# A change to a kernel

A Trainium2 kernel in Tile. Each change is traced through the code before it is run; then its result is given, and at the end why.

## The inputs

The reference program's inputs, by name, type and shape:

~~~text
x: float32 [8, 56, 56, 192]
L0_conv_p_w: float32 [576, 192]
L0_conv_p_b: float32 [576]
L0_conv_q_w: float32 [576, 192]
L0_conv_q_b: float32 [576]
L0_conv_v_w: float32 [576, 192]
L0_conv_v_b: float32 [576]
L0_conv_o_w: float32 [192, 576]
L0_conv_o_b: float32 [192]
L0_conv_slope: float32 [1, 576]
L0_conv_t1_w0: float32 [32, 1]
L0_conv_t1_b0: float32 [32]
L0_conv_t1_ws: float32 [3, 32, 32]
L0_conv_t1_bs: float32 [3, 32]
L0_conv_t1_wo: float32 [576, 32]
L0_conv_t1_bo: float32 [576]
L0_conv_t2_w0: float32 [32, 1]
L0_conv_t2_b0: float32 [32]
L0_conv_t2_ws: float32 [3, 32, 32]
L0_conv_t2_bs: float32 [3, 32]
L0_conv_t2_wo: float32 [576, 32]
L0_conv_t2_bo: float32 [576]
L1_conv_p_w: float32 [576, 192]
L1_conv_p_b: float32 [576]
L1_conv_q_w: float32 [576, 192]
L1_conv_q_b: float32 [576]
L1_conv_v_w: float32 [576, 192]
L1_conv_v_b: float32 [576]
L1_conv_o_w: float32 [192, 576]
L1_conv_o_b: float32 [192]
L1_conv_slope: float32 [1, 576]
L1_conv_t1_w0: float32 [32, 1]
L1_conv_t1_b0: float32 [32]
L1_conv_t1_ws: float32 [3, 32, 32]
L1_conv_t1_bs: float32 [3, 32]
L1_conv_t1_wo: float32 [576, 32]
L1_conv_t1_bo: float32 [576]
L1_conv_t2_w0: float32 [32, 1]
L1_conv_t2_b0: float32 [32]
L1_conv_t2_ws: float32 [3, 32, 32]
L1_conv_t2_bs: float32 [3, 32]
L1_conv_t2_wo: float32 [576, 32]
L1_conv_t2_bo: float32 [576]
L2_conv_dw_kernel: float32 [7, 7, 1, 192]
L2_conv_dw_bias: float32 [192]
L2_conv_ln_gamma: float32 [192]
L2_conv_ln_beta: float32 [192]
L2_conv_w0: float32 [192, 768]
L2_conv_b0: float32 [768]
L2_conv_w1: float32 [768, 192]
L2_conv_b1: float32 [192]
L2_conv_gamma: float32 [192]
L3_conv_Wq: float32 [192, 192]
L3_conv_Wk: float32 [192, 192]
L3_conv_Wv: float32 [192, 192]
L3_conv_Wfc: float32 [192, 192]
L3_conv_bfc: float32 [192]
L3_conv_pos_embedding: float32 [13, 13]
~~~

## The kernel

This version passes the check below. Parts that the changes do not touch are left out, as marked.

~~~python
import math
from contextlib import ExitStack
import numpy as np
import concourse.bacc as bacc
import concourse.bass as bass
import concourse.tile as tile
from concourse import mybir
from concourse.bass_utils import run_bass_kernel_spmd
from concourse.masks import make_identity
F32 = mybir.dt.float32
AF = mybir.ActivationFunctionType
ALU = mybir.AluOpType
AX = mybir.AxisListType
PSUM = bass.MemoryType.PSUM
DRAM = bass.MemoryType.DRAM
B, H, W, C = 8, 56, 56, 192
T = H * W
CH = 96
TT = 448
NT = T // TT
D1 = 576
DC = 64
BC = 32
NB = D1 // BC
GN_EPS = 1e-5
def view(ap, offset, dims):
    return bass.AP(ap.tensor, ap.offset + offset, [ap.ap[0], *dims])
def chunked(ap):
    return ap.rearrange("(k p) t -> p k t", p=CH)
class Net:
    def __init__(self, ctx, tc, dram, inputs):
        self.tc, self.nc, self.dram, self.inp = tc, tc.nc, dram, inputs
        nc = self.nc
# ... lines 34 to 68 stand in the diff
        )
    def pair_gn_tile(self, name):
        return self.const.tile([128, B // 2, 3, 2], F32, name=name)
    def pair_gn_finish(self, pool, psum, st, gn, j, bufs):
        nc = self.nc
        mv = pool.tile([128, 3, 2], F32, name="gn_mv", bufs=2)
        for k in range(3):
            nc.vector.bn_aggr(mv[:, k, :], st[:, k].rearrange("p t s -> p (t s)"))
        def grouped(v):
            ps = psum.tile([128, TT], F32, name="pp", bufs=bufs)
            for m, o, i, n in (
                (0, 0, 0, 2), (1, 0, 2, 1), (2, 1, 2, 1), (3, 2, 2, 1), (4, 2, 0, 1), (5, 2, 1, 1)
            ):
                nc.tensor.matmul(
                    ps[:, o : o + n],
                    self.pmat[:, m, :],
                    v[:, i : i + n],
                    start=m == 0,
                    stop=m == 5,
                )
            return ps[:, :3]
        mean = pool.tile([128, 3], F32, name="gn_mean", bufs=2)
        nc.vector.tensor_copy(mean, grouped(mv[:, :, 0]))
        dev = pool.tile([128, 3], F32, name="gn_dev", bufs=2)
        nc.vector.tensor_sub(dev, mv[:, :, 0], mean)
        nc.vector.tensor_mul(dev, dev, dev)
        nc.vector.tensor_add(dev, dev, mv[:, :, 1])
        std = pool.tile([128, 3], F32, name="gn_std", bufs=2)
        nc.scalar.activation(std, grouped(dev), AF.Sqrt, bias=self.gneps)
        nc.vector.reciprocal(gn[:, j, :, 0], std)
        nc.vector.scalar_tensor_tensor(
            gn[:, j, :, 1], mean, -1.0, gn[:, j, :, 0], ALU.mult, ALU.mult
        )
    def load_pair(self, to, xs, j, tok):
        for s in range(2):
            self.nc.sync.dma_start(to[:, s, :], xs[j + 4 * s][0:128, tok])
            self.nc.sync.dma_start(to[64 * s : 64 * s + 64, 2, :], xs[j + 4 * s][128:C, tok])
    def store_pair(self, xs, j, tok, of):
        for s in range(2):
            self.nc.gpsimd.dma_start(xs[j + 4 * s][0:128, tok], of[:, s, :])
            self.nc.gpsimd.dma_start(xs[j + 4 * s][128:C, tok], of[64 * s : 64 * s + 64, 2, :])
    def decay_tables(self, L):
        nc, tc, inp = self.nc, self.tc, self.inp
        tables = [self.dram.tile([D1, 112], F32, name=f"{L}_tab{d}") for d in range(2)]
        with tc.tile_pool(name="tab", bufs=2) as p, tc.tile_pool(
            name="tab_ps", bufs=2, space=PSUM
        ) as ps:
# ... lines 116 to 118 left out
            for c in range(5):
# ... lines 120 to 127 left out
                while n < 64:
# ... lines 129 to 132 left out
                    if n < 64:
                        sq = p.tile([128, 1], F32, name="sl")
# ... lines 135 to 137 left out
            for d in range(2):
                t = f"{L}_t{d + 1}"
                w0 = p.tile([32, 2], F32, name="w0")
# ... lines 141 to 144 left out
                bs = p.tile([32, 3], F32, name="bs")
# ... lines 146 to 175 left out
        tables = []
        with tc.tile_pool(name="gs", bufs=2) as p, tc.tile_pool(
            name="gs_ps", bufs=2, space=PSUM
        ) as ps:
            xbs = []
            for j in range(B // 2):
                xb = p.tile([128, 3, T], F32, name="xb", bufs=4)
# ... lines 183 to 185 left out
                st = p.tile([128, 3, NT, 6], F32, name="st")
# ... lines 187 to 194 left out
        nc, tc, inp = self.nc, self.tc, self.inp
        GT = 512
        with tc.tile_pool(name="qv", bufs=2) as p, tc.tile_pool(
            name="qv_ps", bufs=2, space=PSUM
        ) as ps:
            w = p.tile([128, 2, 2 * D1], F32, name="w", bufs=1)
            nc.sync.dma_start(w, inp[f"{L}_qv"])
            bias = p.tile([128, 2 * D1], F32, name="bias", bufs=1)
# ... lines 203 to 219 left out
                pp = ps.tile([128, B, 256], F32, name="pp")
# ... lines 221 to 294 left out
    def tno_toeplitz(self, mats, qv, o):
        nc, tc = self.nc, self.tc
        PR, PH = H // 2, H // 4
        with tc.tile_pool(name="tz", bufs=2) as p, tc.tile_pool(
            name="tz_ps", bufs=2, space=PSUM
        ) as ps:
            def load(n):
# ... lines 302 to 306 left out
                for r, eng in ((0, nc.sync), (1, nc.gpsimd)):
                    rows = slice(64 * r, 64 * r + 56)
# ... lines 309 to 311 left out
            def along(q, tm, ot, g):
                pt = ps.tile([128, 2, 512], F32, name="pt")
                for j in range(4):
                    c = 4 * g + j
                    for s in range(2):
                        for r in range(2):
                            rows = slice(64 * r, 64 * r + 56)
# ... lines 319 to 325 left out
                nc.scalar.copy(
                    view(ot, 4 * g, [[112 * BC, 2], [BC, 112], [1, 4]]),
                    view(pt, 0, [[512, 2], [1, 112], [112, 4]]),
                )
            def turned(d, ot, s, half, r, i0, n):
                pz = ps.tile([128, 8, 128], F32, name="pz")
                for i in range(n):
                    at = ((r * PH + i0 + i) * B + 4 * half) * BC
                    nc.tensor.transpose(pz[:, i, :120], ot[:120, at : at + 128], self.ident[:120, :120])
                u = H - 1 - r - 2 * i0
                if d == 0:
                    to = view(s, u * W, [[-2 * W, n], [-PR * W, 2], [1, W]])
                    nc.vector.tensor_copy(to, view(pz, 0, [[128, n], [64, 2], [1, 56]]))
                else:
                    to = view(s, u, [[W, H], [-PR, 2], [-2, n]])
                    nc.vector.tensor_add(to, to, view(pz, 0, [[1, 56], [64, 2], [128, n]]))
            UNITS = [
                (half, r, i0, n) for half in range(2) for r in range(2) for i0, n in ((0, 8), (8, 6))
            ]
            pending = None
            loaded = [load(0), load(1)]
            for n in range(2 * NB + 1):
                ot = None
                if n < 2 * NB:
                    q, tm = loaded.pop(0)
                    if n + 2 < 2 * NB:
                        loaded.append(load(n + 2))
                    ot = p.tile([128, PR * B * BC], F32, name="ot")
                    if n % 2 == 0:
                        s = [p.tile([128, T], F32, name="s", bufs=3) for half in range(2)]
                for u in range(8):
                    if ot is not None:
                        along(q, tm, ot, u)
                    if pending is not None:
                        blk, d, was, to = pending
                        half, *rows = UNITS[u]
                        turned(d, was, to[half], half, *rows)
                        if d == 1 and u % 4 == 3:
                            for b in range(4):
                                nc.gpsimd.dma_start(
                                    o[4 * half + b][blk * BC : (blk + 1) * BC, :],
                                    to[half][32 * b : 32 * b + 32, :],
# ... lines 368 to 374 stand in the diff
        ) as ps:
            pw = p.tile([128, 2, D1], F32, name="pw", bufs=1)
            nc.sync.dma_start(pw, inp[f"{L}_pw"])
            pb = p.tile([128, 5], F32, name="pb", bufs=1)
            nc.sync.dma_start(pb, inp[f"{L}_pb"])
            ow = p.tile([128, 5, C], F32, name="ow", bufs=1)
            nc.sync.dma_start(ow, inp[f"{L}_ow"])
            ob = p.tile([128, 2], F32, name="ob", bufs=1)
            nc.sync.dma_start(ob, inp[f"{L}_ob"])
            HALF = [slice(0, 64), slice(64, 128)]
            def gate(j, t):
                tok = slice(t * TT, (t + 1) * TT)
                x = p.tile([128, 3, TT], F32, name="x", bufs=3)
                self.load_pair(x, xs, j, tok)
                s = p.tile([128, 9, TT], F32, name="s", bufs=3)
                for b in range(2):
                    of = o[j + 4 * b]
                    nc.sync.dma_start(
                        s[:, 4 * b : 4 * b + 4, :], of[0:512, tok].rearrange("(c p) t -> p c t", p=128)
                    )
                    nc.sync.dma_start(s[HALF[b], 8, :], of[512:D1, tok])
                xn = p.tile([128, 3, TT], F32, name="xn")
                for k in range(3):
                    nc.vector.tensor_scalar(
                        xn[:, k, :], x[:, k, :], gn[:, j, k, 0:1], gn[:, j, k, 1:2], ALU.mult, ALU.add
                    )
                g = p.tile([128, 9, TT], F32, name="g")
                def gated(pp, part, bias):
                    pg = p.tile([128, TT], F32, name="pg", bufs=4)
                    nc.scalar.activation(pg, pp, AF.Silu, bias=bias)
                    nc.vector.tensor_mul(g[:, part, :], pg, s[:, part, :])
                new = lambda: ps.tile([128, TT], F32, name="pp", bufs=5)
                for flip, cs in enumerate(((0, 1), (2, 3))):
                    pps = {(c, b): new() for c in cs for b in range(2)}
                    for part in (1, 0) if flip else (0, 1):
                        for c in cs:
                            for b in range(2):
                                rows = HALF[b] if part else slice(0, 128)
# ... lines 413 to 419 left out
                    for c in cs:
                        for b in range(2):
                            gated(pps[c, b], 4 * b + c, pb[:, c : c + 1])
                pp = new()
                for part in range(2):
                    for b in range(2):
                        rows = HALF[b] if part else slice(0, 128)
                        nc.tensor.matmul(
                            pp[HALF[b]],
                            pw[rows, part, 512:D1],
                            xn[rows, 2 if part else b, :],
                            start=part == 0,
                            stop=part == 1,
                        )
                gated(pp, 8, pb[:, 4:5])
                return j, t, x, g
            def project(j, t, x, g, st):
                y = p.tile([128, 3, TT], F32, name="y", bufs=3)
                po = [ps.tile([128, TT], F32, name=f"po{k}", bufs=1) for k in range(3)]
                for b in range(2):
                    for c in range(4):
                        nc.tensor.matmul(
                            po[b], ow[:, c, 0:128], g[:, 4 * b + c, :], start=c == 0, stop=False
                        )
                for b in range(2):
                    nc.tensor.matmul(po[b], ow[HALF[b], 4, 0:128], g[HALF[b], 8, :], start=False, stop=True)
                for b in range(2):
                    nc.tensor.matmul(
                        po[2][HALF[b]], ow[HALF[b], 4, 128:C], g[HALF[b], 8, :], start=True, stop=False
                    )
                for c in range(4):
                    for b in range(2):
                        nc.tensor.matmul(
                            po[2][HALF[b]], ow[:, c, 128:C], g[:, 4 * b + c, :], start=False, stop=c == 3
                        )
                for k in range(3):
                    nc.vector.scalar_tensor_tensor(
                        y[:, k, :], po[k], ob[:, k // 2 : k // 2 + 1], x[:, k, :], ALU.add, ALU.add
                    )
                    nc.vector.bn_stats(st[:, k, t, :], y[:, k, :])
# ... lines 460 to 470 stand in the diff
                for t in range(NT):
                    now = (*gate(j, t), st)
                    if pending is not None:
# ... lines 474 to 646 stand in the diff
        HR = HT * 6
        WR = 49
        NG = 3
        with tc.tile_pool(name="at", bufs=2) as p, tc.tile_pool(
            name="at_ps", bufs=4, space=PSUM
# ... lines 652 to 657 stand in the diff
                nc.sync.dma_start(w, chunked(inp[f"{L}_{n}"]))
                ws.append(w)
            wfc = one("wfc", [128, 6, C])
            for i in range(4):
                nc.sync.dma_start(
                    wfc[32 * i : 32 * i + 32], inp[f"{L}_Wfc"].rearrange("(j p) e -> p j e", p=32)
                )
            bfc = one("bfc", [CH, 2])
            nc.sync.dma_start(bfc, inp[f"{L}_bfc"])
            pos = one("pos", [128, WR])
            nc.sync.dma_start(pos, inp[f"{L}_pos"])
            bias = one("bias", [128, 3, 8, WR])
            nc.sync.dma_start(bias, inp["masks"])
            flat = bias.rearrange("p v n k -> p (v n) k")
            nc.vector.tensor_add(flat, flat, view(pos, 0, [[0, 24], [1, WR]]))
            NE = 5
            ering = []
            for i in range(NE):
                e = one(f"e{i}", [128, 2, 8, 64])
                nc.gpsimd.memset(e, 0.0)
                ering.append(e)
            count = [0]
            def project(b, hh):
                raw = p.tile([CH, 2, 4, 7, W], F32, name="raw", bufs=3)
                for i in range(4):
                    r = 14 * i + 7 * hh + 3
                    for a, n in ((0, 7),) if r + 7 <= H else ((0, H - r), (H - r, 7 - H + r)):
                        at = (r + a) % H * W
                        nc.sync.dma_start(
                            raw[:, :, i, a : a + n, :].rearrange("p k h w -> p k (h w)"),
                            chunked(xs[b])[:, :, at : at + n * W],
                        )
                xr = p.tile([CH, 2, 4 * 7, W], F32, name="xr", bufs=1)
                rw = raw.rearrange("p k i h w -> p k (i h) w")
                for k in range(2):
                    for c, n, c2 in ((3, 53, 0), (0, 3, 53)):
                        to, of = xr[:, k, :, c2 : c2 + n], rw[:, k, :, c : c + n]
                        if k == 0:
                            self.gn_apply(to, of, gn, b, k)
# ... lines 697 to 703 left out
                for i in range(4):
# ... lines 705 to 721 left out
                    for par in range(2):
                        for q0, n in ((0, 48), (48, 1)):
                            of = bass.AP(
# ... lines 725 to 828 left out
            def out(b, hh, raw, ot):
                oj = ot.rearrange("p (t j) -> p t j", j=6)
                for k in range(2):
# ... lines 832 to 842 left out
                    for i in range(4):
                        for c, n, c2 in ((0, 53, 3), (53, 3, 0)):
                            to = raw[:, k, i, :, c2 : c2 + n]
                            of = fs[i // 2][:CH, i % 2, :HT].rearrange("p (h w) -> p h w", w=W)
# ... lines 847 to 849 left out
                for i in range(4):
                    r = 14 * i + 7 * hh + 3
                    for a, n in ((0, 7),) if r + 7 <= H else ((0, H - r), (H - r, 7 - H + r)):
                        at = (r + a) % H * W
# ... lines 854 to 865 left out
            now = None
            while now is None:
                now = step(gen)
            late = None
            for n, (b, hh) in enumerate(units):
                raw, v, qf, kf = now
                gen = project(*units[n + 1]) if n + 1 < len(units) else None
                now = None
                ot = p.tile([128, HR], F32, name="ot")
                pending = None
                for g in range(NG):
# ... lines 877 to 880 left out
                    if gen is not None and now is None:
                        now = step(gen)
                    if pending is not None:
                        weighted(*pending)
                    pending = (g, es, v, ot)
                while gen is not None and now is None:
                    now = step(gen)
                weighted(*pending)
                late = (b, hh, raw, ot)
            out(*late)
def toeplitz_scratch(dram, L):
    qv = dram.tile([NB, T, BC * B], F32, name=f"{L}_prod")
    mats = [dram.tile([NB, 56, BC * 64], F32, name=f"{L}_mat{d}") for d in range(2)]
    return qv, acts(dram, f"{L}_sum", (D1, T)), mats
def acts(dram, name, shape=(C, T)):
    return [dram.tile(list(shape), F32, name=f"{name}_{b}") for b in range(B)]
def _col5(v):
    return np.concatenate([v, np.zeros(64, v.dtype)]).reshape(5, 128).T
def tno_arrays(L, g):
    a = {}
    lay = lambda n: np.stack([g(f"q_{n}").T, g(f"v_{n}").T], -2).reshape(-1, 2, D1 // DC, DC)
    flat = lambda v: v.swapaxes(1, 2).reshape(-1, 2 * D1)
    twice = lambda v: np.stack([v[:128], np.concatenate([v[128:], v[128:]])], 1)
    a[f"{L}_qv"] = twice(flat(lay("w")))
    a[f"{L}_qvb"] = np.broadcast_to(flat(lay("b")), (128, 2 * D1))
    a[f"{L}_pw"] = twice(g("p_w").T)
    pb = g("p_b")
    a[f"{L}_pb"] = np.stack([*pb[:512].reshape(4, 128), np.concatenate([pb[512:], pb[512:]])], 1)
    ow = g("o_w").T
    a[f"{L}_ow"] = np.stack([*ow[:512].reshape(4, 128, C), np.concatenate([ow[512:], ow[512:]])], 1)
    a[f"{L}_ob"] = twice(g("o_b")[:, None])[:, :, 0]
    a[f"{L}_slope"] = g("slope").reshape(D1, 1)
    for t in ("t1", "t2"):
        a[f"{L}_{t}_w0"] = g(f"{t}_w0")
        a[f"{L}_{t}_b0"] = g(f"{t}_b0").reshape(32, 1)
        a[f"{L}_{t}_ws"] = g(f"{t}_ws").transpose(2, 0, 1)
        a[f"{L}_{t}_bs"] = g(f"{t}_bs").T
        a[f"{L}_{t}_wo"] = g(f"{t}_wo").T
# ... lines 919 to 936 stand in the diff
    a[f"{L}_bfc"] = g("bfc").reshape(2, CH).T
    at = np.arange(49)
    by = at[None] // 7 - at[:, None] // 7 + 6, at[None] % 7 - at[:, None] % 7 + 6
    pos = np.zeros((128, 49), np.float32)
    pos[0:49] = pos[64:113] = g("pos_embedding")[by]
    a[f"{L}_pos"] = pos
    return a
def masks():
    off = np.float32(-1e30)
    at = np.arange(49)
    parted = lambda late: np.where(late[:, None] == late[None], np.float32(0.0), off)
    lower, right = parted(at // 7 >= 4), parted(at % 7 >= 4)
    m = np.zeros((128, 3, 8, 49), np.float32)
    m[0:49, 1, 7] = right
# ... lines 951 to 967 stand in the diff
        parts[i][1][:, None] // 6 == parts[o][1] // 6
    )
# ... lines 970 to 978 stand in the diff
def kernel(**inputs):
    g = lambda L: lambda n: np.asarray(inputs[f"{L}_conv_{n}"])
    x = np.asarray(inputs["x"])
    arrays = {
        "x": x.transpose(0, 3, 1, 2).reshape(B, C, T),
        **const_arrays(),
        **tno_arrays("L0", g("L0")),
        **tno_arrays("L1", g("L1")),
        **convnext_arrays("L2", g("L2")),
        **attention_arrays("L3", g("L3")),
    }
    arrays = {f"in_{n}": np.ascontiguousarray(a) for n, a in arrays.items()}
    nc = bacc.Bacc("TRN2", target_bir_lowering=False, num_devices=1)
    inp = {
        n[3:]: nc.dram_tensor(n, a.shape, F32, kind="ExternalInput").ap() for n, a in arrays.items()
    }
    out = nc.dram_tensor("out", (B, C, T), F32, kind="ExternalOutput").ap()
# ... lines 996 to 1011 stand in the diff
~~~

## The check

Each version is built for the chip and then run in the instruction-level simulator with its race detector on. The run must end, and the outputs must be finite and agree with the reference within bounds. A version can fail by a data race, a semaphore race, a deadlock, NaN or inf, wrong values, a read of memory that it has not written, or a refusal by the build. The simulator fills memory that was never written with NaN and refuses most reads of bytes that still belong to an earlier tile. Tile gives a tile its slot at its first write; tiles of one tag take their slots in the order in which the code first writes them, while other ready work may be reordered; a deadlock over slots is found when the kernel is built. The race detector takes semaphore waits and drains, with what follows from them, as order. Queue order serves between TensorE's matmuls and transposes, except in the row-tile case below; on another engine it does not order a compute instruction's write after an earlier compute instruction's read, whatever the distance. It also counts as data races, when nothing orders them, two engines on one PSUM bank and 32-partition quadrant, reads included; two matmuls from different row tiles of one tiling mode into one bank and quadrant; and two Pool instructions in which different Q7 cores both read or both write the same 16 partitions, the cores being counted from each operand's start partition. A wait on an engine's compute instruction covers its earlier compute instructions. Most reads of SBUF or PSUM bytes last written under another tensor's name are refused, padding included.

## Change 1, to the kernel above

~~~diff
--- before.py
+++ after.py
@@ -34,35 +34,10 @@
         self.const = ctx.enter_context(tc.tile_pool(name="const", bufs=1))
         self.ident = self.const.tile([128, 128], F32, name="ident")
         make_identity(nc, self.ident)
-        self.gmat = self.const.tile([CH, CH], F32, name="gmat")
-        nc.sync.dma_start(self.gmat, inputs["gmat"])
         self.pmat = self.const.tile([128, 6, 128], F32, name="pmat")
         nc.sync.dma_start(self.pmat, inputs["pmat"])
         self.gneps = self.const.tile([128, 1], F32, name="gneps")
         nc.gpsimd.memset(self.gneps, GN_EPS)
-    def gn_tile(self, name):
-        return self.const.tile([CH, 2, B, 2], F32, name=name)
-    def gn_finish(self, pool, psum, st, gn, b):
-        nc = self.nc
-        mv = pool.tile([CH, 2, 2], F32, name="gn_mv", bufs=2)
-        for k in range(2):
-            nc.vector.bn_aggr(mv[:, k, :], st[:, k].rearrange("p t s -> p (t s)"))
-        ps = psum.tile([CH, 2, 2], F32, name="gn_ps", bufs=1)
-        nc.tensor.matmul(ps[:, 0, :], self.gmat, mv[:, :, 0], start=True, stop=True)
-        mean = pool.tile([CH, 2], F32, name="gn_mean", bufs=2)
-        nc.vector.tensor_copy(mean, ps[:, 0, :])
-        dev = pool.tile([CH, 2], F32, name="gn_dev", bufs=2)
-        nc.vector.tensor_sub(dev, mv[:, :, 0], mean)
-        nc.vector.tensor_mul(dev, dev, dev)
-        nc.vector.tensor_add(dev, dev, mv[:, :, 1])
-        ps2 = psum.tile([CH, 2, 2], F32, name="gn_ps", bufs=1)
-        nc.tensor.matmul(ps2[:, 0, :], self.gmat, dev, start=True, stop=True)
-        std = pool.tile([CH, 2], F32, name="gn_std", bufs=2)
-        nc.scalar.activation(std, ps2[:, 0, :], AF.Sqrt, bias=self.gneps[:CH])
-        nc.vector.reciprocal(gn[:, :, b, 0], std)
-        nc.vector.scalar_tensor_tensor(
-            gn[:, :, b, 1], mean, -1.0, gn[:, :, b, 0], ALU.mult, ALU.mult
-        )
     def gn_apply(self, out, x, gn, b, k):
         self.nc.vector.tensor_scalar(
             out, x, gn[:, k, b, 0:1], gn[:, k, b, 1:2], ALU.mult, ALU.add
@@ -368,7 +343,7 @@
                                 )
                 if ot is not None:
                     pending = (n // 2, n % 2, ot, s)
-    def tno_out(self, L, xs, gn, o, ys, gn_next, gnd):
+    def tno_out(self, L, xs, gn, o, ys, gn_next):
         nc, tc, inp = self.nc, self.tc, self.inp
         with tc.tile_pool(name="to", bufs=2) as p, tc.tile_pool(
             name="to_ps", bufs=2, space=PSUM
@@ -460,11 +435,6 @@
                 self.store_pair(ys, j, slice(t * TT, (t + 1) * TT), y)
                 if t == NT - 1:
                     self.pair_gn_finish(p, ps, st, gn_next, j, 5)
-                    if gnd is not None:
-                        for b in range(2):
-                            at = (j + 4 * b) * C
-                            nc.gpsimd.dma_start(gnd[at : at + 128, :], gn_next[:, j, b, :])
-                            nc.gpsimd.dma_start(gnd[at + 128 : at + C, :], gn_next[HALF[b], j, 2, :])
             pending = None
             for j in range(B // 2):
                 st = p.tile([128, 3, NT, 6], F32, name="st")
@@ -474,173 +444,225 @@
                         project(*pending)
                     pending = now
             project(*pending)
-    def tno(self, L, xs, gn, ys, gn_next, tables, gnd=None):
+    def tno(self, L, xs, gn, ys, gn_next, tables):
         qv, o, mats = toeplitz_scratch(self.dram, L)
         self.tno_qv(L, xs, gn, qv, tables, mats)
         self.tno_toeplitz(mats, qv, o)
-        self.tno_out(L, xs, gn, o, ys, gn_next, gnd)
-    def convnext(self, L, xs, gnd, ys, gn_next):
+        self.tno_out(L, xs, gn, o, ys, gn_next)
+    def convnext(self, L, xs, gn, ys, gn_next, gnd):
         nc, tc, inp = self.nc, self.tc, self.inp
-        PADW = W + 6
-        VROWS = 5
-        with tc.tile_pool(name="cn", bufs=2) as p, tc.tile_pool(
-            name="cn_ps", bufs=2, space=PSUM
-        ) as ps:
-            one = lambda name, shape: p.tile(shape, F32, name=name, bufs=1)
-            dwk = one("dwk", [128, 3, 49])
-            nc.sync.dma_start(dwk, inp[f"{L}_dwk"])
-            vec = one("vec", [128, 3, 3])
-            nc.sync.dma_start(vec, inp[f"{L}_vec"])
-            lnm = one("lnm", [128, 6, 128])
-            nc.sync.dma_start(lnm, inp["lnm"])
-            w0 = one("w0", [128, 4, 768])
-            nc.sync.dma_start(w0, inp[f"{L}_w0"].rearrange("v p e -> p v e"))
+        PR = H // 2
+        PO = PR + 1
+        HALF = [slice(0, 64), slice(64, 128)]
+        with ExitStack() as outer:
+            p0 = outer.enter_context(tc.tile_pool(name="cn", bufs=1))
+            one = lambda name, shape: p0.tile(shape, F32, name=name)
+            w0 = one("w0", [128, 2, 768])
+            nc.sync.dma_start(w0, inp[f"{L}_w0"])
             b0 = one("b0", [128, 6])
             nc.sync.dma_start(b0, inp[f"{L}_b0"])
             w1 = one("w1", [128, 6, C])
             nc.sync.dma_start(w1, inp[f"{L}_w1"].rearrange("(c p) e -> p c e", p=128))
-            bg = one("bg", [CH, 2, 2])
-            nc.sync.dma_start(bg, inp[f"{L}_bg"])
+            vec = one("vec", [128, 2, 4])
+            nc.sync.dma_start(vec, inp[f"{L}_vec"])
+            nc.vector.tensor_mul(vec[:, :, 3:4], vec[:, :, 3:4], vec[:, :, 2:3])
+            dwb = one("dwb", [112, C])
+            nc.sync.dma_start(dwb, inp[f"{L}_dwb"])
             eps = one("eps", [128, 1])
             nc.gpsimd.memset(eps, 1e-6)
-            diag = one("diag", [128, 3, 49 - 7 * VROWS, 128])
-            for t in range(3):
-                for i in range(7 * VROWS, 49):
-                    nc.gpsimd.tensor_scalar(
-                        diag[:, t, i - 7 * VROWS, :], self.ident, dwk[:, t, i : i + 1], 0.0, ALU.mult, ALU.add
-                    )
-            xps = []
-            for i in range(2):
-                xp = one(f"xp{i}", [128, PADW, PADW])
-                nc.gpsimd.memset(xp, 0.0)
-                xps.append(xp)
-            mean_of = (((0, 0), (1, 1)), ((2, 0), (3, 1), (4, 2)), ((5, 1), (0, 2)))
-            def conv(pair, t, scsh):
-                xp = xps[(pair * 3 + t) % 2]
-                for hh in range(2):
-                    b, r = divmod((pair * 3 + t) * 128, C)
-                    x = p.tile([128, 28, 56], F32, name="x")
-                    n = min(128, C - r)
-                    tok = slice(hh * 1568, (hh + 1) * 1568)
-                    flat = x.rearrange("p h w -> p (h w)")
-                    nc.sync.dma_start(flat[:n], xs[b][r : r + n, tok])
-                    if n < 128:
-                        nc.sync.dma_start(flat[n:], xs[b + 1][0 : 128 - n, tok])
-                    nc.vector.tensor_scalar(
-                        xp[:, 3 + 28 * hh : 31 + 28 * hh, 3:59],
-                        x,
-                        scsh[:, t, 0:1],
-                        scsh[:, t, 1:2],
-                        ALU.mult,
-                        ALU.add,
-                    )
-                acc = p.tile([128, 56, 56], F32, name="acc", bufs=5)
-                for i in range(7 * VROWS):
-                    win = xp[:, i // 7 : i // 7 + 56, i % 7 : i % 7 + 56]
-                    if i == 0:
-                        nc.vector.tensor_scalar(
-                            acc, win, dwk[:, t, 0:1], vec[:, t, 0:1], ALU.mult, ALU.add
+            y = one("y", [112, PO, 2, 2 * C])
+            def conv(j0):
+                with tc.tile_pool(name="cv", bufs=2) as p, tc.tile_pool(
+                    name="cv_ps", bufs=2, space=PSUM
+                ) as ps:
+                    def tokens(part):
+                        n = 1 if part else 2
+                        xts = [p.tile([112, PO, DC, 4], F32, name="xt") for i in range(n)]
+                        for xt in xts:
+                            nc.gpsimd.memset(xt[:, 0], 0.0)
+                        for t in range(NT):
+                            tok = slice(t * TT, (t + 1) * TT)
+                            x = p.tile([128, 4, TT], F32, name="x", bufs=3)
+                            for j in range(2):
+                                for s in range(2):
+                                    b = j0 + j + 4 * s
+                                    if part:
+                                        nc.sync.dma_start(x[HALF[s], j, :], xs[b][128:C, tok])
+                                    else:
+                                        nc.sync.dma_start(x[:, 2 * j + s, :], xs[b][0:128, tok])
+                            for i in range(2 * n):
+                                j, k = (i, 2) if part else (i // 2, i % 2)
+                                nc.scalar.activation(
+                                    x[:, i, :],
+                                    x[:, i, :],
+                                    AF.Identity,
+                                    bias=gn[:, j0 + j, k, 1:2],
+                                    scale=gn[:, j0 + j, k, 0:1],
+                                )
+                            for i in range(0, 4, 2):
+                                pt = ps.tile([112, 2, 512], F32, name="pt")
+                                for r in range(2):
+                                    for k in range(2 * n):
+                                        nc.tensor.transpose(
+                                            pt[:, r, k * 128 : (k + 1) * 128],
+                                            x[:, k, (i + r) * 112 : (i + r + 1) * 112],
+                                            self.ident,
+                                        )
+                                for k, xt in enumerate(xts):
+                                    to = xt[:, 4 * t + i + 1 : 4 * t + i + 3]
+                                    of = view(pt, 64 * k, [[512, 2], [1, DC], [64 * n, 4]])
+                                    if k:
+                                        nc.scalar.copy(to, of)
+                                    else:
+                                        nc.vector.tensor_copy(to, of)
+                        return xts
+                    def block(c0, xt):
+                        for g in range(0, DC, 8):
+                            pc = ps.tile([112, 8, 128], F32, name="pc")
+                            for i in range(8):
+                                c = c0 + g + i
+                                if i % 4 == 0:
+                                    cm = p.tile([128, 4, 4, 112], F32, name="cm", bufs=4)
+                                    nc.sync.dma_start(
+                                        cm.rearrange("p c k w -> p (c k w)"), inp[f"{L}_cm"][c // 4]
+                                    )
+                                for n, k in enumerate((1, 2, 0, 3)):
+                                    m0, m1 = 2 if k == 0 else 0, min(PO, PR + 2 - k)
+                                    nc.tensor.matmul(
+                                        pc[:, i, 4 * m0 : 4 * m1],
+                                        cm[:112, i % 4, k, :],
+                                        xt[:, m0 - 1 + k : m1 - 1 + k, g + i, :],
+                                        start=n == 0 and i % 4 == 0,
+                                        stop=n == 3 and i % 4 == 3,
+                                    )
+                            c = c0 + g
+                            gap, at = (64, c) if c >= 128 else (256, c)
+                            nc.vector.tensor_add(
+                                view(y, at, [[2 * C, 2 * PO], [gap, 2], [1, 8]]),
+                                view(pc, 0, [[2, 2 * PO], [1, 2], [128, 8]]),
+                                view(dwb, c, [[0, 2 * PO], [0, 2], [1, 8]]),
+                            )
+                    xa = tokens(0)
+                    block(0, xa[0])
+                    xb = tokens(1)
+                    block(64, xa[1])
+                    block(128, xb[0])
+            def mlp(j0):
+                with tc.tile_pool(name="ml", bufs=2) as p, tc.tile_pool(
+                    name="ml_ps", bufs=1, space=PSUM
+                ) as ps:
+                    mv = p.tile([112, PO, 4, 2], F32, name="mv", bufs=1)
+                    rstd = p.tile([112, PO, 4], F32, name="rstd", bufs=1)
+                    ych = y.rearrange("p m j c -> p m (j c)")
+                    def stats(m0, m1):
+                        for m in range(m0, m1):
+                            for b in range(4):
+                                st = p.tile([112, 6], F32, name="ln_st", bufs=4)
+                                nc.vector.bn_stats(st, ych[:, m, b * C : (b + 1) * C])
+                                nc.vector.bn_aggr(mv[:, m, b, :], st)
+                        nc.scalar.activation(
+                            rstd[:, m0:m1, :], mv[:, m0:m1, :, 1], AF.Sqrt, bias=eps[:112]
                         )
-                    else:
-                        nc.vector.scalar_tensor_tensor(
-                            acc, win, dwk[:, t, i : i + 1], acc, ALU.mult, ALU.add
-                        )
-                for r in range(NT):
-                    pc = ps.tile([128, 8, 56], F32, name="pc")
-                    for i in range(7 * VROWS, 49):
-                        dy, dx = divmod(i, 7)
-                        nc.tensor.matmul(
-                            pc,
-                            diag[:, t, i - 7 * VROWS, :],
-                            xp[:, 8 * r + dy : 8 * r + dy + 8, dx : dx + 56],
-                            start=i == 7 * VROWS,
-                            stop=i == 48,
-                        )
-                    rows = acc[:, 8 * r : 8 * r + 8, :]
-                    nc.vector.tensor_add(rows, rows, pc)
-                return acc.rearrange("p h w -> p (h w)")
-            def channel_means(o, tiles):
-                pm = ps.tile([128, TT], F32, name="pm")
-                for i, (m, j) in enumerate(mean_of[o]):
-                    nc.tensor.matmul(
-                        pm, lnm[:, m, :], tiles[j], start=i == 0, stop=i == len(mean_of[o]) - 1
-                    )
-                return pm
-            def layer_norm(accs, r):
-                ys = [a[:, r * TT : (r + 1) * TT] for a in accs]
-                yc = []
-                for o in range(3):
-                    c = p.tile([128, TT], F32, name="yc", bufs=4)
-                    nc.vector.tensor_sub(c, ys[o], channel_means(o, ys))
-                    yc.append(c)
-                sqs = []
-                for o in range(3):
-                    sq = p.tile([128, TT], F32, name="sq", bufs=4)
-                    nc.scalar.activation(sq, yc[o], AF.Square)
-                    sqs.append(sq)
-                for o in range(3):
-                    var = channel_means(o, sqs)
-                    std = p.tile([128, TT], F32, name="std")
-                    nc.scalar.activation(std, var, AF.Sqrt, bias=eps)
-                    nc.vector.reciprocal(std, std)
-                    nc.vector.tensor_mul(yc[o], yc[o], std)
-                    nc.scalar.activation(
-                        ys[o], yc[o], AF.Identity, bias=vec[:, o, 2:3], scale=vec[:, o, 1:2]
-                    )
-            def expand(b, t, accs):
-                tok = slice(t * TT, (t + 1) * TT)
-                hs = []
-                for c in range(6):
-                    ph = ps.tile([128, TT], F32, name="ph")
-                    for k in range(2):
-                        nc.tensor.matmul(
-                            ph,
-                            w0[:, 2 * (b % 2) + k, c * 128 : (c + 1) * 128],
-                            accs[b % 2 + k][:, tok],
-                            start=k == 0,
-                            stop=k == 1,
-                        )
-                    h = p.tile([128, TT], F32, name="h", bufs=9)
-                    nc.scalar.activation(h, ph, AF.Gelu, bias=b0[:, c : c + 1])
-                    hs.append(h)
-                return b, t, hs
-            def contract(b, t, hs, st):
-                tok = slice(t * TT, (t + 1) * TT)
-                x = p.tile([CH, 2, TT], F32, name="xr")
-                nc.sync.dma_start(x, chunked(xs[b])[:, :, tok])
-                y = p.tile([CH, 2, TT], F32, name="y")
-                for k in range(2):
-                    po = ps.tile([CH, TT], F32, name="po", bufs=1)
-                    for c in range(6):
-                        nc.tensor.matmul(
-                            po, w1[:, c, k * CH : (k + 1) * CH], hs[c], start=c == 0, stop=c == 5
-                        )
-                    nc.vector.tensor_scalar(
-                        y[:, k, :], po, bg[:, k, 0:1], bg[:, k, 1:2], ALU.add, ALU.mult
-                    )
-                nc.vector.tensor_add(y, y, x)
-                for k in range(2):
-                    nc.vector.bn_stats(st[:, k, t, :], y[:, k, :])
-                nc.gpsimd.dma_start(chunked(ys[b])[:, :, tok], y)
-                if t == NT - 1:
-                    self.gn_finish(p, ps, st, gn_next, b)
-            pending = None
-            for pair in range(B // 2):
-                scsh = p.tile([128, 3, 2], F32, name="scsh")
-                rows = gnd[pair * 384 : (pair + 1) * 384, :]
-                nc.sync.dma_start(scsh, rows.rearrange("(t p) s -> p t s", p=128))
-                accs = [conv(pair, t, scsh) for t in range(3)]
-                for r in range(NT):
-                    layer_norm(accs, r)
-                for b in (2 * pair, 2 * pair + 1):
-                    st = p.tile([CH, 2, NT, 6], F32, name="st")
+                        nc.vector.reciprocal(rstd[:, m0:m1, :], rstd[:, m0:m1, :])
+                    def normalize(m):
+                        for b in range(4):
+                            v = ych[:, m, b * C : (b + 1) * C]
+                            nc.vector.tensor_scalar(
+                                v, v, mv[:, m, b, 0:1], rstd[:, m, b : b + 1], ALU.subtract, ALU.mult
+                            )
+                    def channels(t, j):
+                        z = p.tile([128, 3, TT], F32, name="z")
+                        for k in range(3):
+                            pz = ps.tile([128, 512], F32, name="pz")
+                            at = slice(128 * k, 128 * k + 128)
+                            for i in range(4):
+                                nc.tensor.transpose(
+                                    pz[:, i * 112 : (i + 1) * 112], y[:, 4 * t + i, j, at], self.ident[:112, :112]
+                                )
+                            lo = 0 if t else W
+                            bs = dict(bias=vec[:, k % 2 if k < 2 else 0, 1:2], scale=vec[:, k % 2 if k < 2 else 0, 0:1])
+                            nc.scalar.activation(z[:, k, lo:], pz[:, lo:TT], AF.Identity, **bs)
+                            if t == 0:
+                                pz = ps.tile([128, 512], F32, name="pz")
+                                nc.tensor.transpose(pz[:, :112], y[:, PR, j, at], self.ident[:112, :112])
+                                nc.scalar.activation(z[:, k, :W], pz[:, :W], AF.Identity, **bs)
+                        return z
+                    Z = (0, 2, 1)
+                    def expand(t, j, z):
+                        h = p.tile([128, 2, 6, TT], F32, name="h")
+                        for n in range(3):
+                            flip = n % 2
+                            cs = (2 * n, 2 * n + 1)
+                            phs = {(c, s): ps.tile([128, TT], F32, name="pp", bufs=4) for c in cs for s in range(2)}
+                            for part in (1, 0) if flip else (0, 1):
+                                for c in cs:
+                                    for s in range(2):
+                                        rows = HALF[s] if part else slice(0, 128)
+                                        nc.tensor.matmul(
+                                            phs[c, s],
+                                            w0[rows, part, 128 * c : 128 * c + 128],
+                                            z[rows, Z[2 if part else s], :],
+                                            start=part == flip,
+                                            stop=part != flip,
+                                        )
+                            for c in cs:
+                                for s in range(2):
+                                    nc.scalar.activation(h[:, s, c, :], phs[c, s], AF.Gelu, bias=b0[:, c : c + 1])
+                        return h
+                    def pieces(t):
+                        return [(0, (8 * t - 1) * W, TT)] if t else [(0, 55 * W, W), (W, 0, TT - W)]
+                    def contract(t, j, h, st):
+                        x = p.tile([128, 3, TT], F32, name="x")
+                        for to, at, n in pieces(t):
+                            self.load_pair(x[:, :, to : to + n], xs, j, slice(at, at + n))
+                        po = [ps.tile([128, TT], F32, name=f"po{k}") for k in range(3)]
+                        for s in range(2):
+                            for c in range(6):
+                                nc.tensor.matmul(
+                                    po[s], w1[:, c, 0:128], h[:, s, c, :], start=c == 0, stop=c == 5
+                                )
+                        for c in range(6):
+                            for s in range(2):
+                                nc.tensor.matmul(
+                                    po[2][HALF[s]], w1[:, c, 128:C], h[:, s, c, :], start=c == 0, stop=c == 5
+                                )
+                        o = p.tile([128, 3, TT], F32, name="o")
+                        for k in range(3):
+                            v = vec[:, k // 2, :]
+                            nc.scalar.activation(
+                                o[:, k, :], po[k], AF.Identity, bias=v[:, 3:4], scale=v[:, 2:3]
+                            )
+                        nc.vector.tensor_add(o, o, x)
+                        for k in range(3):
+                            nc.vector.bn_stats(st[:, k, t, :], o[:, k, :])
+                        for of, at, n in pieces(t):
+                            self.store_pair(ys, j, slice(at, at + n), o[:, :, of : of + n])
+                        if t == NT - 1:
+                            self.pair_gn_finish(p, ps, st, gn_next, j, 4)
+                            for s in range(2):
+                                at = (j + 4 * s) * C
+                                nc.gpsimd.dma_start(gnd[at : at + 128, :], gn_next[:, j, s, :])
+                                nc.gpsimd.dma_start(gnd[at + 128 : at + C, :], gn_next[HALF[s], j, 2, :])
+                    stats(PR, PO)
+                    stats(0, 8)
+                    sts = [p.tile([128, 3, NT, 6], F32, name=f"st{j}", bufs=1) for j in range(2)]
+                    pending = None
                     for t in range(NT):
-                        now = (*expand(b, t, accs), st)
-                        if pending is not None:
-                            contract(*pending)
-                        pending = now
-            contract(*pending)
-    def attention(self, L, xs, gn, ys, vd):
+                        for m in ([PR] if t == 0 else []) + list(range(4 * t, 4 * t + 4)):
+                            normalize(m)
+                        for j in range(2):
+                            z = channels(t, j)
+                            now = (t, j0 + j, expand(t, j, z), sts[j])
+                            if t == 0 and j == 0:
+                                stats(8, PR)
+                            if pending is not None:
+                                contract(*pending)
+                            pending = now
+                    contract(*pending)
+            for j0 in range(0, B // 2, 2):
+                conv(j0)
+                mlp(j0)
+    def attention(self, L, xs, gnd, ys, vd):
         nc, tc, inp = self.nc, self.tc, self.inp
         HT = T // 8
         ST = HT // 4
@@ -652,6 +674,9 @@
         ) as ps:
             one = lambda name, shape: p.tile(shape, F32, name=name, bufs=1)
             bank2 = lambda: ps.tile([128, 2, 512], F32, name="bank2")
+            gn = one("gn", [CH, 2, B, 2])
+            for b in range(B):
+                nc.sync.dma_start(gn[:, :, b, :], chunked(gnd[b * C : (b + 1) * C, :]))
             ws = []
             for n in ("Wq", "Wk", "Wv"):
                 w = one(n, [CH, 2, C])
@@ -919,18 +944,26 @@
         a[f"{L}_{t}_bo"] = _col5(g(f"{t}_bo"))
     return a
 def convnext_arrays(L, g):
-    pack = lambda v: np.concatenate([v, v]).reshape(3, 128, *v.shape[1:]).swapaxes(0, 1)
-    w0 = g("w0")
-    pad = np.zeros((64, w0.shape[1]), w0.dtype)
+    twice = lambda v: np.stack([v[:128], np.concatenate([v[128:], v[128:]])], 1)
+    dwk = g("dw_kernel").reshape(7, 7, C)
+    cm = np.zeros((C, 4, 2, W, 2, W), np.float32)
+    at = np.arange(W)
+    for k in range(4):
+        for i in range(2):
+            for o in range(2):
+                for dx in range(7):
+                    dy = 2 * k + i - o
+                    if 0 <= dy < 7:
+                        w = at[(at - dx + 3 >= 0) & (at - dx + 3 < W)]
+                        cm[:, k, i, w, o, w - dx + 3] = dwk[dy, dx][:, None]
+    cm = cm.reshape(C // 4, 4, 4, 112, 112).transpose(0, 3, 1, 2, 4).reshape(C // 4, 112, -1)
     return {
-        f"{L}_dwk": pack(g("dw_kernel").reshape(49, C).T),
-        f"{L}_vec": np.stack([pack(g(n)) for n in ("dw_bias", "ln_gamma", "ln_beta")], -1),
-        f"{L}_w0": np.stack(
-            [w0[:128], np.concatenate([w0[128:], pad]), np.concatenate([pad, w0[:64]]), w0[64:]]
-        ),
+        f"{L}_cm": np.concatenate([cm, cm[:, :16]], 1),
+        f"{L}_dwb": np.broadcast_to(g("dw_bias"), (112, C)),
+        f"{L}_w0": twice(g("w0")),
         f"{L}_b0": g("b0").reshape(6, 128).T,
         f"{L}_w1": g("w1"),
-        f"{L}_bg": np.stack([g(n).reshape(2, CH).T for n in ("b1", "gamma")], -1),
+        f"{L}_vec": twice(np.stack([g(n) for n in ("ln_gamma", "ln_beta", "gamma", "b1")], 1)),
     }
 def attention_arrays(L, g):
     a = {f"{L}_{n}": g(n) for n in ("Wq", "Wk", "Wv", "Wfc")}
@@ -951,17 +984,8 @@
     m[64:113, 2] = lower[:, None]
     return m
 def const_arrays():
-    low = np.arange(128) < 64
-    lnm = np.zeros((6, 128, 128), np.float32)
-    lnm[0] = 1.0
-    lnm[1][low] = 1.0
-    lnm[2][:, low] = 1.0
-    lnm[3] = low[:, None] == low[None]
-    lnm[4][:, ~low] = 1.0
-    lnm[5][~low] = 1.0
     lag = np.arange(111)
     tvec = np.where(lag < 55, -(lag + 1), lag - 55).astype(np.float32)
-    group = np.arange(CH) // 6
     at = np.arange(128)
     parts = [(at * 0, at), (at * 0 + 1, at), (at // 64, 128 + at % 64)]
     same = lambda i, o: (parts[i][0][:, None] == parts[o][0]) & (
@@ -970,9 +994,7 @@
     pmat = np.stack([same(*io) for io in ((0, 0), (2, 0), (2, 1), (2, 2), (0, 2), (1, 2))])
     pmat = (pmat / 6.0).astype(np.float32)
     return {
-        "gmat": ((group[:, None] == group[None]) / 6.0).astype(np.float32),
         "masks": masks(),
-        "lnm": (lnm / np.float32(C)).transpose(1, 0, 2),
         "tvec": np.broadcast_to(tvec, (32, 111)),
         "pmat": pmat.swapaxes(0, 1),
     }
@@ -996,16 +1018,16 @@
     with tile.TileContext(nc) as tc, ExitStack() as ctx:
         dram = ctx.enter_context(tc.tile_pool(name="dram", bufs=1, space=DRAM))
         net = Net(ctx, tc, dram, inp)
-        gn = [net.pair_gn_tile(f"gn{i}") for i in range(3)] + [net.gn_tile("gn3")]
+        gn = [net.pair_gn_tile(f"gn{i}") for i in range(4)]
         gnd = dram.tile([B * C, 2], F32, name="gnd")
         x0 = [inp["x"][b] for b in range(B)]
         x1, x2, x3 = (acts(dram, f"x{i}") for i in (1, 2, 3))
         vd = acts(dram, "vd", (T, C))
         tables = net.start(x0, gn[0])
         net.tno("L0", x0, gn[0], x1, gn[1], tables[0])
-        net.tno("L1", x1, gn[1], x2, gn[2], tables[1], gnd)
-        net.convnext("L2", x2, gnd, x3, gn[3])
-        net.attention("L3", x3, gn[3], [out[b] for b in range(B)], vd)
+        net.tno("L1", x1, gn[1], x2, gn[2], tables[1])
+        net.convnext("L2", x2, gn[2], x3, gn[3], gnd)
+        net.attention("L3", x3, gnd, [out[b] for b in range(B)], vd)
     r = run_bass_kernel_spmd(nc, [arrays], core_ids=[0])
     y = r.results[0]["out"]
     return y.reshape(B, C, H, W).transpose(0, 2, 3, 1)
~~~

### Trace

1. Hunks in order.
- Net: `gmat`, `gn_tile` and `gn_finish` go; const keeps `ident`, `pmat`, `gneps`.
- tno_out and tno lose `gnd` and its four-way store.
- convnext is rewritten. It has outer pool "cn" (w0, b0, w1, vec, dwb, eps, y), inner pool "cv" (xt, x, cm; PSUM pt, pc), then "ml" (mv, rstd, z, h, x, o, st; PSUM pz, pp, po0-2).
- attention builds `gn` [96,2,8,2] from `gnd`.
- Host: `L2_cm`, `L2_dwb`, `L2_w0`, `L2_vec` are new or repacked; `lnm` and `gmat` go.
- kernel: four pair gn tiles; `gnd` is now written by convnext.

2. Removed names. Does anything printed still read `gmat`, `gn_finish`, `gn_tile` or `lnm`? tno and start use `pair_gn_finish`, and attention takes its scales from `gnd`. None is left in the printed lines.

3. `tokens`, part 0. n=2, so two xt are made. x[:, 2j+s] holds channels 0-127, and gn index (j0+i//2, i%2) matches the pair layout. Trip t=0, i=0: r=0 and r=1 each transpose four blocks into pt[:, r, 0:512], one bank each. Copies go to xt[:, 1:3] through view stride 128, images 0..3. Trip t=3, i=2 writes slots 15,16. Last, t=6, i=2, writes 27,28. Slot 0 is memset, so all 29 slots are written. Part 1: n=1, two transposes per r, columns j*128+s*64+c, view stride 64. The layout agrees.

4. xt slots. The tag has two buffers, and the part 1 xt needs the slot of xa[0]. `block(0, xa[0])` stands before `tokens(1)`, so its last reader precedes in code order; no cycle arises.

5. `block`. For k=1, m is 0..28 and rhs is slots 0..28; k=2 takes m 0..27, slots 1..28; k=0 takes m 2..28, slots 1..27; k=3 takes m 0..26, slots 2..28. No index leaves xt. Output pair m holds rows 2m-1+o: input row 2(m+k-2)+i minus dy=2k+i-o plus 3 gives exactly that. Host `cm` sends input w to w-dx+3, the right tap.

6. Written bits in pc. i=0..3 share one 2 KiB bank. Only i=0, n=0 has start, and its 112 output partitions round to all four quadrants. Does i=1 accumulate on old data? Its columns have clear bits after that first_mm, so its k=1 matmul overwrites 116 columns and the other three add. The Trainium skill's page on PSUM names this idiom for disjoint columns. i=4 starts the second bank. The add reads columns 0..115 only, all written.

7. y layout. For c<128 the two images land at c and 256+c; for c>=128 at c and c+64. Each j block of 384 is thus s0 low, s0 high, s1 high, s1 low. Blocks of 192 in `ych` are whole images, so LayerNorm statistics cover the right channels. Blocks of 128 give z0=s0 low, z1=both tails, z2=s1 low, and `Z = (0, 2, 1)` picks them. vec index 0,1,0 fits.

8. Operand `view(pc...)` is the only PSUM input of its tensor_add; dwb and y are SBUF. GpSimd's only compute here is memsets of SBUF. These are legal. `cm` DRAM is (48,128,1792) against a tile of 4*4*112=1792 columns: equal.

9. mlp order. `stats(PR, PO)` and `stats(0, 8)` precede normalize of 28, 0..3; t=0, j=0 then issues `stats(8, PR)`; t=1 needs 4..7, already done; t=2 needs 8..11, done. The t=0 tile replaces row -1 by row 55 through y[:, PR], partitions 0-55, and `pieces(0)` gives tokens 55*W and 0..391. At t=6, tokens begin at 47*W and end at 55*W, so every row is stored once.

10. PSUM banks. cv: pt 2 banks x2 plus pc 2 banks x2 = 8. ml: pz 1, pp 4, po0-2 3 = 8. Both fit exactly. In expand, the row-half matmuls of s=0 and s=1 aim at separate pp tiles, hence separate banks. po[2] halves differ by column position with K=128, so no row tiles meet in one bank and quadrant.

11. gnd. All B*C rows are written for j=0..3, s=0,1 before attention's loads in code order, and Tile tracks the DRAM tile. chunked gives [96,2,2], which matches `gn[:, :, b, :]`.

12. SBUF during conv. "cv" opens inside "cn", so both are live with const. Bytes per partition:
- const: ident 512, pmat 3072, gneps 32 (padded), four gn 4*96=384. Sum 4000.
- cn: w0 2*768*4=6144; b0 32; w1 6*192*4=4608; vec 32; dwb 192*4=768; eps 32; y 29*2*384*4=89088. Sum 100704.
- cv: xt 29*64*4*4=29696, two slots, 59392; x 4*448*4=7168, three slots, 21504; cm 4*4*112*4=7168, four slots, 28672. Sum 109568.
Total 4000+100704+109568 = 214272.

13. Against which limit? The Trainium skill's page on SBUF gives 224 KiB active minus 16 KiB of descriptor scratch on trn2, about 208 KiB, or 212992 bytes. 214272 exceeds that by 1280. Is any of it overcounted? Fewer partitions (112) do not shrink the reservation. Without padding only some 84 bytes vanish (gneps, b0, vec and eps rounding). The slot counts are as written: `bufs=3` on x, `bufs=4` on cm, pool default 2 on xt; "cn" has one of each. Nothing in cn can be freed, because y and the weights live across conv and mlp. The overrun stands, though the limit is stated as approximate.

14. The other phase: ml holds about mv 928, rstd 480, z 10752, h 43008, x 10752, o 10752 and some small tiles, near 79 KB, over cn and const. That fits easily. Attention gains 128 bytes but loses a 128-byte const tile and `gmat`, less one 96-byte gn, so no growth.

15. Weighing. Indexing, accumulation, layout and ordering close on printed lines. The one failure is capacity: cn plus cv plus const is 1280 bytes above the usable partition, which the build would meet before any run. The doubt is whether the real limit is exactly 208 KiB. The forecast is a build refusal for space when the "cv" pool is placed.

Verdict before the run: the build refuses it (chance of passing: 27 in 100).

### Result

The version was refused by the build.

~~~text
ValueError: Not enough space for pool "cv" with 107 kb per partition, max_allocated=0 in MemoryType.SB. There was 105.59375 kb per partition left
  Pool allocated at kernel.py:475
  line 1018, in kernel: with tile.TileContext(nc) as tc, ExitStack() as ctx:
~~~

## Trying a fix

Step 12 found it: its `cv` sum, 109568 bytes, is the message's 107 kb; the 105.59375 kb left is 108128 bytes, so 1440 must go. One `cm` slot is 7168. `cm` serves four channels, so three slots hold a block's two and one ahead.

~~~diff
--- before.py
+++ after.py
@@ -523,5 +523,5 @@
                                 c = c0 + g + i
                                 if i % 4 == 0:
-                                    cm = p.tile([128, 4, 4, 112], F32, name="cm", bufs=4)
+                                    cm = p.tile([128, 4, 4, 112], F32, name="cm", bufs=3)
                                     nc.sync.dma_start(
                                         cm.rearrange("p c k w -> p (c k w)"), inp[f"{L}_cm"][c // 4]
~~~

`cv` falls to 102400 bytes, 5728 under what was left, and the later `ml` pool is smaller. Each `cm` is read only by the matmuls of its four channels, before the third tile after it is written, so three slots form no cycle. The values do not change. The remaining risk is a fault in the rewritten convnext that the refusal hid; its indexing, PSUM banks and start flags close on recount. Chance of passing: 85 in 100.

The patched version passed the check.

The run confirms that three `cm` slots fit and that no fault hidden behind the refusal shows in the simulator; the patched version was not run on a chip. The patch cures the fault for the check and gives up one tile of `cm` prefetch. The reasoning for the patch is false at "a block's two": a `block` call covers 64 channels and sixteen `cm` tiles, and two serve one `pc` group of eight channels.

## Why change 1 failed

The rule is in the message: a pool must fit in what the pools still open leave. The Trainium skill's page on SBUF gives about 208 KiB usable per partition on trn2. Before the change, convnext had one pool for both its phases and no 89088-byte `y` held in an outer pool across them, and its tiles fitted.

On a chip. The build refuses this version, so no program exists and nothing reaches a chip.

The trace in hindsight. The forecast was right, and by the real cause: steps 12 and 13 decided it.

Step 13's 1280 is right against the nominal 212992 bytes, but step 15 is false at "1280 bytes above the usable partition": the overrun that the build met is 1440. The other 160 bytes lie in a slightly smaller limit or in tiles not printed.

Step 13 is false at "some 84 bytes vanish (gneps, b0, vec and eps rounding)": the padding is 28 + 8 + 0 + 28 = 64, as `vec` is exactly 32 bytes.

The result settles the doubt whether the limit lies near 208 KiB. The patched version bears out the steps on indexing, accumulation and banks in the simulator, since only a slot count differs. Step 2's claim that `start` uses `pair_gn_finish` rests on left-out lines, since the printed part of `start` shows no such call.

To carry over. When a change adds tiles or slots, or opens a pool while others are open, add up bytes per partition times slots for every pool open at once, padding included, against the roughly 208 KiB the SBUF page gives. Here dropping one 7168-byte slot was enough.
